# A change to a kernel

A Trainium2 kernel in Tile. Each change is traced through the code before it is run; then its result is given, and at the end why.

## The inputs

The reference program's inputs, by name, type and shape:

~~~text
x: float32 [4, 96, 56, 56]
L0_conv_w_qkv: float32 [144, 96]
L0_conv_w_proj: float32 [96, 48]
L0_conv_b_proj: float32 [96]
L1_conv_w_in: float32 [384, 96]
L1_conv_conv_w: float32 [192, 1, 3, 3]
L1_conv_conv_b: float32 [192]
L1_conv_x_proj_weight: float32 [8, 38, 192]
L1_conv_dt_projs_weight: float32 [8, 192, 6]
L1_conv_dt_projs_bias: float32 [8, 192]
L1_conv_A_logs: float32 [1536, 16]
L1_conv_Ds: float32 [1536]
L1_conv_ln_w: float32 [192]
L1_conv_ln_b: float32 [192]
L1_conv_w_out: float32 [96, 192]
L2_conv_w1: float32 [192, 96]
L2_conv_b1: float32 [192]
L2_conv_w2: float32 [96, 192]
L2_conv_b2: float32 [96]
L2_conv_ln_w: float32 [96]
L2_conv_ln_b: float32 [96]
L3_conv_in_proj_w: float32 [384, 96]
L3_conv_conv_w: float32 [192, 1, 3, 3]
L3_conv_conv_b: float32 [192]
L3_conv_x_proj_w: float32 [4, 38, 192]
L3_conv_dt_proj_w: float32 [4, 192, 6]
L3_conv_dt_proj_b: float32 [4, 192]
L3_conv_A_log: float32 [4, 192, 16]
L3_conv_Ds: float32 [4, 192]
L3_conv_ln_g: float32 [192]
L3_conv_ln_b: float32 [192]
L3_conv_c1_w: float32 [384, 192, 1, 1]
L3_conv_c1_b: float32 [384]
L3_conv_bn1_g: float32 [384]
L3_conv_bn1_b: float32 [384]
L3_conv_bn1_m: float32 [384]
L3_conv_bn1_v: float32 [384]
L3_conv_c2_w: float32 [384, 1, 3, 3]
L3_conv_c2_b: float32 [384]
L3_conv_bn2_g: float32 [384]
L3_conv_bn2_b: float32 [384]
L3_conv_bn2_m: float32 [384]
L3_conv_bn2_v: float32 [384]
L3_conv_c3_w: float32 [96, 384, 1, 1]
L3_conv_c3_b: float32 [96]
L3_conv_se1_w: float32 [48, 96]
L3_conv_se1_b: float32 [48]
L3_conv_se2_w: float32 [96, 48]
L3_conv_se2_b: float32 [96]
~~~

## The kernel

This version passes the check below. Parts that the changes do not touch are left out, as marked.

~~~python
from contextlib import ExitStack, contextmanager
import numpy as np
import concourse.bass as bass
import concourse.tile as tile
from concourse import mybir
from concourse.masks import make_identity
F32 = mybir.dt.float32
AF = mybir.ActivationFunctionType
ALU = mybir.AluOpType
AX = mybir.AxisListType
PSUM = bass.MemoryType.PSUM
DRAM = bass.MemoryType.DRAM
B, C, H, W = 4, 96, 56, 56
L = H * W
CH = 448
NCH = L // CH
HEADS, HD = 3, 16
DI, NS, R = 192, 16, 6
NB = DI // 64
NPAIR = B // 2
FF = 2 * DI
WIN = 7
KT = 112
NKT = L // KT
# ... lines 25 to 27 left out
def flat(t):
    return t.rearrange("p a b -> p (a b)")
# ... lines 30 to 32 left out
def spread(ap, n):
    p, c = ap.shape
    return ap.unsqueeze(1).to_broadcast([p, n, c])
@contextmanager
def in_order(tc):
    traced = tc.nc.cur_bb.bb.instructions
    first = traced[-1]
    yield
    start = next(k for k in reversed(range(len(traced))) if traced[k] is first) + 1
    last = {}
    for i in traced[start:]:
        if i.engine in last:
            tc.add_manual_dep(
                i, last[i.engine].name,
                mybir.DependencyInfo(mybir.DependencyClass.NoSync, mybir.DependencyReason.DATA),
                reason="in_order",
            )
        last[i.engine] = i
class Net:
    def __init__(self, ctx, tc, d):
        self.tc, self.nc, self.d = tc, tc.nc, d
        nc = self.nc
        cp = ctx.enter_context(tc.tile_pool(name="const", bufs=1))
        self.ident = cp.tile([128, 128], F32, name="ident")
# ... lines 57 to 59 left out
        self.eps = cp.tile([128, 1], F32, name="eps")
# ... lines 61 to 66 left out
    def group_norm(self, x, xn, sp, ps, tag):
        nc = self.nc
        st = sp.tile([C, NCH, 6], F32, name="gn_st")
        for c in range(NCH):
            nc.vector.bn_stats(st[:, c, :], x[:, c * CH : (c + 1) * CH])
        mv = sp.tile([C, 2], F32, name="gn_mv")
# ... lines 73 to 85 left out
        rs = sp.tile([C, 1], F32, name="gn_rs")
        nc.vector.reciprocal(rs, sd)
        nc.vector.tensor_scalar(xn, x, mg, rs, ALU.subtract, ALU.mult)
    def layer0(self, xin, xout):
        nc, tc = self.nc, self.tc
        scale = C ** -0.5
# ... lines 92 to 94 left out
        LEAD = 160
        pairs = (0, 1), (2, 3)
        with ExitStack() as cx:
            wp = cx.enter_context(tc.tile_pool(name="l0w", bufs=1))
            s1 = cx.enter_context(tc.tile_pool(name="l0b", bufs=1))
            ss = cx.enter_context(tc.tile_pool(name="l0s", bufs=2))
            psA = cx.enter_context(tc.tile_pool(name="l0pA", bufs=1, space=PSUM))
# ... lines 102 to 118 left out
            for b in range(B):
                x = s1.tile([128, L], F32, name="x", tag="qa", bufs=2)
                (nc.sync if b % 2 == 0 else nc.scalar).dma_start(x[:C], xin[b])
                xn = s1.tile([128, L], F32, name=f"xn{b}")
# ... lines 123 to 137 left out
            def project(h, c):
                if c == 0:
                    qas.append(s1.tile([128, L], F32, name="qa", bufs=2))
                    kas.append(s1.tile([128, L], F32, name="ka", bufs=2))
                cs = slice(c * CH, (c + 1) * CH)
# ... lines 143 to 195 left out
            def gathered(s):
                h, qc, t = s
                nk = n128[t][1]
                if t == 0:
                    sc["acc"] = psA.tile([128, 512], F32, name="acc")
                for bs in pairs:
                    for i, b in enumerate(bs):
                        nc.tensor.matmul(
                            sc["acc"][rows[b], :CH], va[:nk, t, h, b, :], sc[s, bs][:nk, i],
                            start=t == 0, stop=t == NT - 1,
                        )
            def finish(h, qc):
                cs = slice(qc * CH, (qc + 1) * CH)
                a = ss.tile([128, CH], F32, name="a")
                nc.vector.tensor_copy(a, sc["acc"][:, :CH])
# ... lines 211 to 224 left out
                xs = []
# ... lines 226 to 243 left out
            with in_order(tc):
                sc = {}
                ended = []
# ... lines 247 to 251 left out
                for n, u in enumerate(units[:LEAD]):
                    ps = []
                    for bs in pairs:
                        if places % 3 < 2:
                            p = psE.tile([128, 2, 512], F32, name="s")
                            two = [p[:, 0], p[:, 1]]
                            ps.append((bs[0], p))
                        else:
                            two = [bank() for _ in bs]
# ... lines 261 to 264 left out
                    for b, p in ps:
                        largest(u, b, p)
                    if ended:
                        into_row(*ended.pop())
                    if u[2] == NCH - 1:
                        of_tile(*u[:2])
                        ended.append(u[:2])
# ... lines 272 to 276 left out
                tiles = LEAD // NCH
                done = iter(())
# ... lines 279 to 282 left out
                for at in range(len(steps) + 1):
                    new = steps[at + 1] if at + 1 < len(steps) else None
                    old = steps[at - 1] if at > 0 else None
                    one_pair, other = pairs if at % 2 == 0 else pairs[::-1]
                    if new is not None and new[2] == 0:
                        q1 = (new[1] + 1) * CH
                        assert tiles - len(ended) >= new[0] * NT + -(-q1 // 128)
                    first = [b for b in other if at_u[b] < len(units)]
                    second = [b for b in one_pair[at // 2 % 2 :][:1] if at_u[b] < len(units)]
                    for bs, more in ((one_pair, first), (other, second)):
                        if new is not None:
                            weigh(new, bs)
                        ps = [bank() for _ in more]
                        for b, p in zip(more, ps):
# ... lines 297 to 299 left out
                        for b, p in zip(more, ps):
                            largest(units[at_u[b]], b, p)
                            at_u[b] += 1
                        if old is not None and (bs == one_pair) == bool(first):
                            gathered(old)
                            if old[2] == 0 and old[1] == 0:
                                h = old[0]
                                tag = {"tag": "xn0"} if h == HEADS - 1 else {}
                                aos.append(s1.tile([128, L], F32, name=f"ao{h}", **tag))
                            if old[2] == NT - 1:
                                done = finish(*old[:2])
                                next(done)
                    if ended:
                        into_row(*ended.pop(0))
                    if tiles < len(units) // NCH and min(at_u) >= (tiles + 1) * NCH:
                        t = divmod(tiles, NT)
                        of_tile(*t)
                        ended.append(t)
                        tiles += 1
                    next(done, None)
                    r = at - NCH * NT - 4
                    if r >= 0 and r % 6 == 0 and r < 6 * NCH:
                        project(2, r // 6)
                for _ in done:
                    pass
    def padded(self, pool):
        nc = self.nc
        two = [pool.tile([128, H + 2, W + 2], F32, name=f"xp{i}") for i in range(2)]
        for xp in two:
            nc.gpsimd.memset(xp[:, 0, :], 0.0)
            nc.gpsimd.memset(xp[:, H + 1, :], 0.0)
# ... lines 331 to 352 stand in the diff
                    p = ps.tile([128, 512], F32, name="d")
                    q = p[:, :CH].rearrange("p (h w) -> p h w", w=W)
                    for k in range(on_pe):
                        nc.tensor.matmul(q, old["dg"][:, k, :], tap(k), start=k == 0, stop=k == on_pe - 1)
                if now is not None:
                    now["fill"](c, now["xp"][:, 1 + 8 * c : 9 + 8 * c, 1 : W + 1])
                if old is not None:
# ... lines 360 to 365 stand in the diff
            {o: dram.tile([128, NB, L], F32, name=f"l1u{pr}{o}") for o in orders} for pr in range(NPAIR)
        ]
        xs = [dram.tile([C, L], F32, name=f"l1x{b}") for b in range(B)]
        with ExitStack() as cx:
            wp = cx.enter_context(tc.tile_pool(name="iw", bufs=1))
            sp = cx.enter_context(tc.tile_pool(name="ib", bufs=2))
            s1 = cx.enter_context(tc.tile_pool(name="i1", bufs=1))
            ss = cx.enter_context(tc.tile_pool(name="is", bufs=2))
            ps = cx.enter_context(tc.tile_pool(name="ip", bufs=4, space=PSUM))
            win = self.load(wp, "l1_win")
            cw = self.load(wp, "l1_cw")
            cb = self.load(wp, "l1_cb")
            two = self.padded(s1)
            xn = []
            for b in range(B):
                x = s1.tile([C, L], F32, name=f"xn{b}")
                (nc.sync if b % 2 == 0 else nc.scalar).dma_start(x, xin[b])
                xn.append(x)
            def normalise(b):
                self.group_norm(xn[b], xn[b], ss, ps, "p")
                nc.sync.dma_start(xs[b], xn[b])
            def tile_of(pr, j):
                kept = {}
                def fill(c, dst):
                    p = ps.tile([128, 512], F32, name="p")
                    for half in range(2):
                        nc.tensor.matmul(
                            p[64 * half : 64 * half + 64, :CH], win[:, 64 * j : 64 * j + 64],
                            xn[2 * pr + half][:, c * CH : (c + 1) * CH], start=True, stop=True,
                        )
                    nc.scalar.copy(dst, p[:, :CH].rearrange("p (h w) -> p h w", w=W))
                def cols(parts):
                    cv = kept["cv"]
                    if parts[0] == 0:
                        kept["t"] = sp.tile([128, W, H], F32, name="t", bufs=3)
                    for i in parts:
                        nc.scalar.copy(
                            kept["t"][:, 8 * i : 8 * i + 8, :], view(cv, 8 * i, [[1, 8], [W, H]])
                        )
                    if parts[-1] == NCH - 1:
                        nc.sync.dma_start(us[pr]["cols"][:, j, :], flat(kept["t"]))
                def ended(c, p):
                    if c == 0:
                        kept["cv"] = sp.tile([128, H, W], F32, name="cv")
                    nc.scalar.activation(
                        kept["cv"][:, 8 * c : 8 * c + 8, :], p, AF.Silu, bias=cb[:, j : j + 1]
                    )
                    if last:
                        last[0]((c,))
                    if c < NCH - 1:
                        return
                    cv = kept["cv"]
                    nc.sync.dma_start(us[pr]["rows"][:, j, :], flat(cv))
                    dup = s1.tile([128, H, 2 * W], F32, name="dup")
                    nc.gpsimd.tensor_copy(dup[:, :, 0:W], cv)
                    nc.gpsimd.tensor_copy(dup[:, :, W : 2 * W], cv)
                    for o, at in (("diag", 1), ("anti", -1)):
                        t = sp.tile([128, W, H], F32, name="t", bufs=3)
                        nc.gpsimd.tensor_copy(
                            t, view(dup, 0 if at > 0 else W, [[1, W], [2 * W + at, H]])
# ... lines 426 to 432 stand in the diff
                    normalise(b)
                self.convolve([tile_of(pr, j) for pr in range(NPAIR) for j in range(NB)], two, sp, ps)
                last[0](tuple(range(NCH)))
        return us, xs
    def scans(self, us, dram, ks):
        nc, tc = self.nc, self.tc
        ng = 4
        ngrp = NS // ng
        nk = len(ks)
        NT = 32
        NC = CH // NT
        NC2 = NC // 2
        twice = [o in ("diag", "anti") for o, _ in ks]
        ys = [dram.tile([B, (1 + t) * L, DI], F32, name=f"l1y{k}") for k, t in enumerate(twice)]
        with in_order(tc), ExitStack() as cx:
            wp = cx.enter_context(tc.tile_pool(name="sw", bufs=1))
            st1 = cx.enter_context(tc.tile_pool(name="sst", bufs=2))
            bp = cx.enter_context(tc.tile_pool(name="sbig", bufs=6))
            hp = cx.enter_context(tc.tile_pool(name="sh", bufs=6))
            p2 = cx.enter_context(tc.tile_pool(name="s2", bufs=2))
            pse = cx.enter_context(tc.tile_pool(name="spe", bufs=3, space=PSUM))
            pst = cx.enter_context(tc.tile_pool(name="spt", bufs=2, space=PSUM))
            psy = cx.enter_context(tc.tile_pool(name="spy", bufs=1, space=PSUM))
# ... lines 456 to 459 left out
            nc.vector.tensor_scalar(na, na, -1.0, None, ALU.mult)
            def wide():
                return pst.tile([128, 2, 512], F32, name="t")
            chunks = []
            for pr in range(NPAIR):
                for k, (o, rev) in enumerate(ks):
                    for i in range(NCH):
                        chunks.append(dict(
                            pr=pr, k=k, src=us[pr][o], rev=rev, i=i, c=NCH - 1 - i if rev else i,
                        ))
            states = {}
            def prepare(s):
                k, c = s["k"], s["c"]
                u = p2.tile([128, NB, CH], F32, name="u", bufs=3)
                nc.sync.dma_start(u, s["src"][:, :, c * CH : (c + 1) * CH])
                s["u"] = u
                yield
                yield
# ... lines 478 to 483 left out
                nc.scalar.copy(xd, p[:, :CH])
# ... lines 485 to 488 left out
                yield
# ... lines 490 to 495 left out
                yield
                yield
# ... lines 498 to 518 left out
            def fetch(s):
                g = len(s["bm"])
                t = bp.tile([128, ng, CH], F32, name="bm")
                for half in range(2):
                    row = s["bc"][half, g * ng : (g + 1) * ng, :]
                    nc.sync.dma_start(
                        t[64 * half : 64 * half + 64],
                        bass.AP(row.tensor, row.offset, [[0, 64], [CH, ng], [1, CH]]),
                    )
                s["bm"].append(t)
# ... lines 529 to 556 left out
            def turned(p, h):
                s, j, g = p
                t = wide()
                q = s["q", j, g]
                for c in range(NC2):
                    nc.tensor.transpose(
                        flat(t)[:, 128 * c : 128 * c + 128],
                        view(q, h * NC2 + c, [[NC, 128]]), self.ident,
                    )
                s["t", j, g, h] = t
# ... lines 567 to 571 left out
            def outputs(p, h):
# ... lines 573 to 617 left out
            coming = iter(())
            for at in range(len(pieces) + 1):
                p = pieces[at] if at < len(pieces) else None
                old = pieces[at - 1] if at > 0 else None
                new = pieces[at + 1] if at + 1 < len(pieces) else None
                turn = at % per
                if p is not None and turn == 0:
# ... lines 625 to 629 left out
                    coming = prepare(nxt) if nxt is not None else iter(())
# ... lines 631 to 670 left out
    def norm_rows(self, acc, lng, lnb, ss):
        nc = self.nc
        st = ss.tile([KT, 4, 6], F32, name="st")
        mv = ss.tile([KT, 4, 2], F32, name="mv")
        for i in range(4):
            nc.vector.bn_stats(st[:, i, :], acc[:, i, :])
            nc.vector.bn_aggr(mv[:, i, :], st[:, i, :])
        sd = ss.tile([KT, 4], F32, name="sd")
        nc.scalar.activation(sd, mv[:, :, 1], AF.Sqrt, bias=self.eps[:KT])
        rs = ss.tile([KT, 4], F32, name="rs")
        nc.vector.reciprocal(rs, sd)
        for i in range(4):
            nc.vector.tensor_scalar(
                acc[:, i, :], acc[:, i, :], mv[:, i, 0:1], rs[:, i : i + 1],
                ALU.subtract, ALU.mult,
            )
        nc.vector.tensor_tensor(acc, acc, spread(lng, 4), ALU.mult)
        nc.vector.tensor_tensor(acc, acc, spread(lnb, 4), ALU.add)
    def layer1(self, xin, xout, dram):
        nc, tc = self.nc, self.tc
        us, xs = self.into_scan(xin, dram, ("rows", "cols", "diag", "anti"))
        ks = [(o, rev) for two in (("rows", "cols"), ("diag", "anti")) for rev in (0, 1) for o in two]
        ys = self.scans(us, dram, ks)
        with ExitStack() as cx:
            wp = cx.enter_context(tc.tile_pool(name="ow", bufs=1))
            sp = cx.enter_context(tc.tile_pool(name="ob", bufs=2))
            ss = cx.enter_context(tc.tile_pool(name="os", bufs=3))
            ps = cx.enter_context(tc.tile_pool(name="op", bufs=3, space=PSUM))
            psz = cx.enter_context(tc.tile_pool(name="oz", bufs=2, space=PSUM))
            wz = wp.tile([C, DI], F32, name="wz")
            nc.sync.dma_start(wz, self.d["l1_win"][:, DI : 2 * DI])
            lng, lnb = (self.load_rows(wp, f"l1_{n}") for n in ("lnw", "lnb"))
# ... lines 703 to 712 left out
            four = [KT, 4, DI]
            for b in range(B):
                pr, half = divmod(b, 2)
                xn = sp.tile([C, L], F32, name="xn")
                nc.sync.dma_start(xn, xs[b])
                for t0 in range(0, NKT, 4):
                    cs = slice(t0 * KT, (t0 + 4) * KT)
                    u = ss.tile([128, NB, CH], F32, name="u")
                    nc.sync.dma_start(u, us[pr]["rows"][:, :, cs])
                    yk = []
                    for k, (o, rev) in enumerate(ks):
                        y = ss.tile(four, F32, name=f"y{k}", bufs=2)
                        src = ys[k][b]
# ... lines 726 to 747 left out
                    acc = yk[0]
# ... lines 749 to 753 left out
                    for i in range(4):
                        at = (t0 + i) * KT
# ... lines 756 to 761 left out
                        p = ps.tile([128, 512], F32, name="pn")
# ... lines 763 to 770 left out
                    p = ps.tile([128, 512], F32, name="pn")
# ... lines 772 to 777 left out
    def layer2(self, xin, xout):
        nc, tc = self.nc, self.tc
        with ExitStack() as cx:
            wp = cx.enter_context(tc.tile_pool(name="l2w", bufs=1))
            sp = cx.enter_context(tc.tile_pool(name="l2b", bufs=2))
            s1 = cx.enter_context(tc.tile_pool(name="l21", bufs=1))
            ss = cx.enter_context(tc.tile_pool(name="l2s", bufs=2))
# ... lines 785 to 787 left out
            w1, b1, w2, b2, lnw, lnb = (
# ... lines 789 to 795 left out
            for b in range(B):
# ... lines 797 to 802 left out
                for c in range(NCH):
                    cs = slice(c * CH, (c + 1) * CH)
# ... lines 805 to 826 left out
                    rs = ss.tile([C, CH], F32, name="rn")
# ... lines 828 to 841 left out
                for i in range(NKT):
                    t0, t1 = max(0, i - 4), min(NKT - 1, i + 4)
# ... lines 844 to 847 left out
                    qs = slice(i * KT, (i + 1) * KT)
# ... lines 849 to 873 left out
                    dg = ss.tile([KT, KT], F32, name="dg")
# ... lines 875 to 890 left out
                for c in range(NCH):
                    cs = slice(c * CH, (c + 1) * CH)
                    hid = ss.tile([C, 2, CH], F32, name="hid")
                    for a in range(2):
                        p = misc()
                        nc.tensor.matmul(
                            p[:C, :CH], w1[:, a * C : (a + 1) * C], enh[:, cs], start=True, stop=True
                        )
                        nc.scalar.activation(hid[:, a, :], p[:C, :CH], AF.Relu, bias=b1[:, a : a + 1])
# ... lines 900 to 903 left out
                    nc.vector.scalar_tensor_tensor(o, p[:C, :CH], b2, enh[:, cs], ALU.add, ALU.add)
                    nc.vector.tensor_tensor(o, o, x[:, cs], ALU.add)
                    nc.gpsimd.dma_start(xout[b][:, cs], o)
    def into_layer3(self, xin, dram):
        nc, tc = self.nc, self.tc
        xs = [dram.tile([C, L], F32, name=f"l3x{b}") for b in range(B)]
        us = {o: dram.tile([B, DI, L], F32, name=f"l3u{o}") for o in ("rows", "cols")}
        with ExitStack() as cx:
            wp = cx.enter_context(tc.tile_pool(name="iw", bufs=1))
            sp = cx.enter_context(tc.tile_pool(name="ib", bufs=2))
            s1 = cx.enter_context(tc.tile_pool(name="i1", bufs=1))
            ss = cx.enter_context(tc.tile_pool(name="is", bufs=2))
            ps = cx.enter_context(tc.tile_pool(name="ip", bufs=4, space=PSUM))
            win = self.load(wp, "l3_win")
            cw = self.load(wp, "l3_cw")
            cb = self.load(wp, "l3_cb")
            two = self.padded(s1)
            xn = []
            for b in range(B):
                x = s1.tile([C, L], F32, name=f"xn{b}")
                (nc.sync if b % 2 == 0 else nc.scalar).dma_start(x, xin[b])
                xn.append(x)
            def normalise(b):
                self.group_norm(xn[b], xn[b], ss, ps, "p")
                nc.sync.dma_start(xs[b], xn[b])
            def tile_of(pr, j):
                kept = {}
                def fill(c, dst):
                    p = ps.tile([128, 512], F32, name="p")
                    for half in range(2):
                        nc.tensor.matmul(
                            p[64 * half : 64 * half + 64, :CH], win[:, 64 * j : 64 * j + 64],
                            xn[2 * pr + half][:, c * CH : (c + 1) * CH], start=True, stop=True,
                        )
                    nc.scalar.copy(dst, p[:, :CH].rearrange("p (h w) -> p h w", w=W))
                def store(o, a):
                    for half in range(2):
                        nc.sync.dma_start(
                            us[o][2 * pr + half, 64 * j : 64 * j + 64, :],
                            flat(a[64 * half : 64 * half + 64]),
                        )
                def cols(parts):
                    cv = kept["cv"]
                    if parts[0] == 0:
                        kept["t"] = sp.tile([128, W, H], F32, name="t")
                    for i in parts:
                        nc.scalar.copy(
                            kept["t"][:, 8 * i : 8 * i + 8, :], view(cv, 8 * i, [[1, 8], [W, H]])
                        )
                    if parts[-1] == NCH - 1:
                        store("cols", kept["t"])
                def ended(c, p):
                    if c == 0:
                        kept["cv"] = sp.tile([128, H, W], F32, name="cv")
                    nc.scalar.activation(
                        kept["cv"][:, 8 * c : 8 * c + 8, :], p, AF.Silu, bias=cb[:, j : j + 1]
                    )
                    if last:
                        last[0]((c,))
# ... lines 963 to 969 stand in the diff
                    normalise(b)
                self.convolve([tile_of(pr, j) for pr in range(NPAIR) for j in range(NB)], two, sp, ps)
                last[0](tuple(range(NCH)))
        return xs, us
    def cumulative(self, us, dram):
        nc, tc = self.nc, self.tc
        NBK = 3
        TB = 31
        TW = NBK * TB
        TP = TW + 1
        nchk = (L + TW - 1) // TW
        ys = [dram.tile([B, L, DI], F32, name=f"l3y{k}") for k in range(4)]
        with in_order(tc), ExitStack() as cx:
            wp = cx.enter_context(tc.tile_pool(name="sw", bufs=1))
            p2 = cx.enter_context(tc.tile_pool(name="s2", bufs=2))
            big = cx.enter_context(tc.tile_pool(name="sbig", bufs=3))
            lntiny = wp.tile([128, 1], F32, name="lntiny")
            nc.vector.memset(lntiny, float(np.log(1e-12)))
            tera = wp.tile([96, 96], F32, name="tera")
            nc.vector.tensor_scalar(tera, self.ident[:96, :96], 1e12, None, ALU.mult)
            psz = cx.enter_context(tc.tile_pool(name="spz", bufs=1, space=PSUM))
            psq = cx.enter_context(tc.tile_pool(name="spq", bufs=2, space=PSUM))
            psm = cx.enter_context(tc.tile_pool(name="spm", bufs=1, space=PSUM))
# ... lines 993 to 1005 left out
            def prepare(ks, c):
                got = []
                for k in ks:
                    rev = k % 2
                    s0 = TW * c
                    tv = min(TW, L - s0)
                    t0 = L - s0 - tv if rev else s0
# ... lines 1013 to 1015 left out
                    src = us["rows" if k < 2 else "cols"]
                    for dh in range(2):
                        nc.sync.dma_start(
                            u[:, dh, :, off : off + tv],
                            src[:, 96 * dh : 96 * dh + 96, t0 : t0 + tv].rearrange("b d t -> d b t"),
                        )
                    got.append(dict(k=k, rev=rev, t0=t0, tv=tv, off=off, u=u))
                yield None
                yield None
                for s in got:
                    k, u = s["k"], s["u"]
                    p = misc()
                    for dh in range(2):
                        nc.tensor.matmul(
                            p[:32, : B * TP], xd[:, dh, k, :], u[:, dh].rearrange("p b t -> p (b t)"),
                            start=dh == 0, stop=dh == 1,
                        )
                    for b in range(B):
                        for dh in range(2):
# ... lines 1035 to 1084 left out
                nc.scalar.activation(
                    bt.rearrange("p h i n -> p (h i n)"), p[:, : 2 * NBK * NS], AF.Identity,
                    bias=rbias, scale=rmask,
# ... lines 1088 to 1091 left out
                for s in got:
# ... lines 1093 to 1099 left out
                    if c > 0:
                        old = tots[k]
# ... lines 1102 to 1142 left out
            coming = [iter(()), None]
# ... lines 1144 to 1178 left out
            def weights(st):
# ... lines 1180 to 1189 left out
                tr = tri[:, s["rev"], 0:TB].unsqueeze(1).to_broadcast([128, NS, TB])
# ... lines 1191 to 1219 left out
            def out(st):
# ... lines 1221 to 1227 left out
                nc.gpsimd.tensor_tensor(
                    view(y, 0, [[32, 3], [96, 2], [1, 32]]),
                    view(t, 0, [[512, 3], [256, 2], [1, 32]]), view(t, 32, [[512, 3], [256, 2], [1, 32]]),
                    ALU.add,
                )
                a, e = max(lo, s["off"]), min(lo + TB, s["off"] + s["tv"])
                at = s["t0"] + a - s["off"]
                for b in range(B):
                    nc.sync.dma_start(
                        ys[k][b, at : at + e - a, :], y[32 * b + a - lo : 32 * b + e - lo, :]
                    )
            todo = blocks()
            def draw():
                return [next(todo, None) for _ in range(2)]
            now, nxt = draw(), draw()
            for st in (*now, *nxt):
                zhalf(st, 0)
                zhalf(st, 1)
            for st in now:
                inverse(st)
            for st in now:
                phis(st)
            weights(now[0])
            into_sum(now[0])
            sums(now[0], 0)
            sums(now[0], 1)
            while now[0] is not None:
                third = draw()
                for i, st in enumerate(now):
                    coming_up = (now[1], nxt[0])[i]
# ... lines 1258 to 1260 left out
                    if coming_up is not None:
                        weights(coming_up)
# ... lines 1263 to 1273 left out
                    times(st, 3)
                    carry(st)
                    wide = tick()[1]
                    if third[i] is not None and not wide:
                        zhalf(third[i], 1)
                    if coming_up is not None:
                        sums(coming_up, 0)
                        sums(coming_up, 1)
                    if third[i] is not None and wide:
                        zhalf(third[i], 1)
                    tick()
                    out(st)
                now, nxt = nxt, third
        return ys
    def layer3(self, xin, xout, dram):
        nc, tc = self.nc, self.tc
        xs, us = self.into_layer3(xin, dram)
        ys = self.cumulative(us, dram)
        NM = FF // 128
# ... lines 1293 to 1304 stand in the diff
                nc.vector.tensor_tensor(dsum, dsum, ds[:, k, :], ALU.add)
            c1, c2, c3, c3b, se1, se1b, se2, se2b = (
                self.load(wp, f"l3_{n}") for n in ("c1", "c2", "c3", "c3b", "se1", "se1b", "se2", "se2b")
            )
            affine = []
            for n in ("bn1", "bn2"):
                bn = self.load(wp, f"l3_{n}")
                sc = wp.tile([128, NM], F32, name=f"{n}_sc")
                nc.scalar.activation(sc, bn[:, 4, :], AF.Sqrt, bias=self.eps)
                ri = wp.tile([128, NM], F32, name=f"{n}_ri")
                nc.vector.reciprocal(ri, sc)
                nc.vector.tensor_tensor(sc, ri, bn[:, 1, :], ALU.mult)
                sh = wp.tile([128, NM], F32, name=f"{n}_sh")
                nc.vector.tensor_tensor(sh, bn[:, 0, :], bn[:, 3, :], ALU.subtract)
                nc.vector.tensor_tensor(sh, sh, sc, ALU.mult)
# ... lines 1320 to 1403 stand in the diff
                nc.scalar.activation(gate, p[:C, 0:1], AF.Sigmoid, bias=se2b)
# ... lines 1405 to 1424 stand in the diff
        dram = ctx.enter_context(tc.tile_pool(name="dram", bufs=1, space=DRAM))
        x = [d["x"][b] for b in range(B)]
        for n in layers:
            if n == layers[-1]:
                xo = [d["out"][b] for b in range(B)]
            else:
                xo = [dram.tile([C, L], F32, name=f"x{n}{b}") for b in range(B)]
            if n % 2:
                (net.layer1 if n == 1 else net.layer3)(x, xo, dram)
            else:
                (net.layer0 if n == 0 else net.layer2)(x, xo)
            x = xo
def paired(a):
    a = a.reshape(NB, 64, *a.shape[1:]).swapaxes(0, 1)
    return np.concatenate([a, a], 0)
def constants():
    i = np.arange(C)
    group = (i[:, None] // 3 == i[None, :] // 3).astype(np.float32)
# ... lines 1443 to 1445 left out
    dy = 2 * (k // KT - 4) + k % KT // W - q // W
    dx = k % KT % W - q % W
# ... lines 1448 to 1456 left out
def layouts(inputs):
    f = {k: np.asarray(v) for k, v in inputs.items()}
    p0, p1, p2, p3 = "L0_conv_", "L1_conv_", "L2_conv_", "L3_conv_"
    d = {"x": f["x"].reshape(B, C, L)}
# ... lines 1461 to 1470 left out
    def scan_weights(lay, win, cw, cb, xp, dtw, dtb, alog, dsk):
        nk = xp.shape[0]
        d[lay + "_win"] = win.T
        d[lay + "_cw"] = paired(cw.reshape(DI, 9))
        d[lay + "_cb"] = paired(cb)
        a = np.zeros((2, 64, NB, nk, 2, 64), np.float32)
        t = xp.reshape(nk, R + 2 * NS, NB, 64).transpose(3, 2, 0, 1)
# ... lines 1478 to 1504 left out
    xp = f[p3 + "x_proj_w"].reshape(4, R + 2 * NS, 2, 96).transpose(3, 2, 0, 1)
# ... lines 1506 to 1525 left out
    for n, bias in (("bn1", "c1_b"), ("bn2", "c2_b")):
# ... lines 1527 to 1547 left out
~~~

## The check

Each version is built for the chip and then run in the instruction-level simulator with its race detector on. The run must end, and the outputs must be finite and agree with the reference within bounds. A version can fail by a data race, a semaphore race, a deadlock, NaN or inf, wrong values, a read of memory that it has not written, or a refusal by the build. The simulator fills memory that was never written with NaN and refuses most reads of bytes that still belong to an earlier tile. Tile gives a tile its slot at its first write; tiles of one tag take their slots in the order in which the code first writes them, while other ready work may be reordered; a deadlock over slots is found when the kernel is built.

## Change 1, to the kernel above

~~~diff
--- before.py
+++ after.py
@@ -331,22 +331,21 @@
             nc.gpsimd.memset(xp[:, 1 : H + 1, 0:1], 0.0)
             nc.gpsimd.memset(xp[:, 1 : H + 1, W + 1 : W + 2], 0.0)
         return two
-    def convolve(self, tiles, two, sp, ps):
+    def convolve(self, tiles, two, sp, ps, beside=lambda: None):
         nc = self.nc
-        on_pe = 4
         for j in range(len(tiles) + 1):
             now = tiles[j] if j < len(tiles) else None
             old = tiles[j - 1] if j > 0 else None
             if now is not None:
                 now["xp"] = two[j % 2]
-                dg = now["dg"] = sp.tile([128, on_pe, 128], F32, name="dg")
-                for k in range(on_pe):
+                dg = now["dg"] = sp.tile([128, 4, 128], F32, name="dg")
+                for k in range(now["on_pe"]):
                     nc.vector.tensor_scalar(
                         dg[:, k, :], self.ident, now["weights"][:, k : k + 1], None, ALU.mult
                     )
             for c in range(NCH):
                 if old is not None:
-                    xp, w = old["xp"], old["weights"]
+                    xp, w, on_pe = old["xp"], old["weights"], old["on_pe"]
                     def tap(k):
                         y = 8 * c + k // 3
                         return xp[:, y : y + 8, k % 3 : k % 3 + W]
@@ -360,6 +359,7 @@
                     for k in range(on_pe, 9):
                         nc.vector.scalar_tensor_tensor(q, tap(k), w[:, k : k + 1], q, ALU.mult, ALU.add)
                     old["ended"](c, q)
+                beside()
     def into_scan(self, xin, dram, orders):
         nc, tc = self.nc, self.tc
         us = [
@@ -426,7 +426,7 @@
                         )
                         nc.sync.dma_start(us[pr][o][:, j, :], flat(t))
                     last[:] = [cols]
-                return dict(weights=cw[:, j, :], fill=fill, ended=ended)
+                return dict(weights=cw[:, j, :], on_pe=4, fill=fill, ended=ended)
             with in_order(tc):
                 last = []
                 for b in range(B):
@@ -963,7 +963,7 @@
                     if c == NCH - 1:
                         store("rows", kept["cv"])
                         last[:] = [cols]
-                return dict(weights=cw[:, j, :], fill=fill, ended=ended)
+                return dict(weights=cw[:, j, :], on_pe=4, fill=fill, ended=ended)
             with in_order(tc):
                 last = []
                 for b in range(B):
@@ -1293,12 +1293,19 @@
         with ExitStack() as cx:
             wp = cx.enter_context(tc.tile_pool(name="ow", bufs=1))
             ga = cx.enter_context(tc.tile_pool(name="og", bufs=1))
-            ps = cx.enter_context(tc.tile_pool(name="op", bufs=3, space=PSUM))
+            sp = cx.enter_context(tc.tile_pool(name="ob", bufs=2))
+            s1 = cx.enter_context(tc.tile_pool(name="o1", bufs=1))
+            ss = cx.enter_context(tc.tile_pool(name="os", bufs=2))
+            ps = cx.enter_context(tc.tile_pool(name="op", bufs=2, space=PSUM))
             psz = cx.enter_context(tc.tile_pool(name="oz", bufs=1, space=PSUM))
-            psd = cx.enter_context(tc.tile_pool(name="od", bufs=3, space=PSUM))
+            pst = cx.enter_context(tc.tile_pool(name="ot", bufs=2, space=PSUM))
+            psd = cx.enter_context(tc.tile_pool(name="od", bufs=2, space=PSUM))
             wz = wp.tile([C, DI], F32, name="wz")
             nc.sync.dma_start(wz, self.d["l3_win"][:, DI : 2 * DI])
             lng, lnb, ds = (self.load_rows(wp, n) for n in ("l3_lnw", "l3_lnb", "l3_d"))
+            wg = wp.tile([C, DI], F32, name="wg")
+            nc.vector.tensor_tensor(wg, wz, lng[:C], ALU.mult)
+            nc.vector.tensor_tensor(wz, wz, lnb[:C], ALU.mult)
             dsum = wp.tile([KT, DI], F32, name="dsum")
             nc.vector.tensor_tensor(dsum, ds[:, 0, :], ds[:, 1, :], ALU.add)
             for k in (2, 3):
@@ -1320,84 +1327,138 @@
                 nc.vector.tensor_tensor(sh, sh, bn[:, 2, :], ALU.add)
                 affine.append((sc, sh))
             (s1c, s1h), (s2c, s2h) = affine
-            def gathered(b, g, sp, ss):
-                xn = sp.tile([C, L], F32, name="xn")
-                nc.sync.dma_start(xn, xs[b])
-                for t0 in range(0, NKT, 4):
-                    four = [KT, 4, DI]
-                    yk = []
-                    for k in range(4):
-                        y = ss.tile(four, F32, name=f"y{k}")
-                        if k < 2:
-                            src = ys[k][b, t0 * KT : (t0 + 4) * KT, :].rearrange("(t p) d -> p t d", p=KT)
-                            nc.sync.dma_start(y, src)
-                        else:
-                            for r in range(2):
-                                src = ys[k][b].rearrange("(w h) d -> w h d", h=H)[
-                                    :, 2 * t0 + r : 2 * t0 + r + 7 : 2, :
-                                ]
-                                nc.sync.dma_start(y[r * W : (r + 1) * W], src)
-                        yk.append(y)
-                    acc = yk[0]
-                    for k in (1, 2, 3):
-                        nc.vector.tensor_tensor(acc, acc, yk[k], ALU.add)
-                    nc.vector.tensor_tensor(acc, acc, spread(dsum, 4), ALU.add)
-                    self.norm_rows(acc, lng, lnb, ss)
-                    z = psz.tile([KT, 4, 256], F32, name="z")
+            gs = {}
+            four = [KT, 4, DI]
+            def fetch(b, c):
+                t0 = 4 * c
+                ys_ = []
+                for k in range(4):
+                    y = ss.tile(four, F32, name=f"y{k}")
+                    if k < 2:
+                        src = ys[k][b, t0 * KT : (t0 + 4) * KT, :].rearrange("(t p) d -> p t d", p=KT)
+                        nc.sync.dma_start(y, src)
+                    else:
+                        for r in range(2):
+                            src = ys[k][b].rearrange("(w h) d -> w h d", h=H)[
+                                :, 2 * t0 + r : 2 * t0 + r + 7 : 2, :
+                            ]
+                            nc.sync.dma_start(y[r * W : (r + 1) * W], src)
+                    ys_.append(y)
+                xn = ss.tile([C, CH], F32, name="xn")
+                nc.sync.dma_start(xn, xs[b][:, c * CH : (c + 1) * CH])
+                return dict(b=b, c=c, ys=ys_, xn=xn)
+            def added(q):
+                y = q["ys"]
+                nc.gpsimd.tensor_tensor(y[0], y[0], y[1], ALU.add)
+                nc.gpsimd.tensor_tensor(y[2], y[2], y[3], ALU.add)
+                nc.gpsimd.tensor_tensor(y[0], y[0], y[2], ALU.add)
+                nc.gpsimd.tensor_tensor(y[0], y[0], spread(dsum, 4), ALU.add)
+            def statistics(q):
+                acc = q["ys"][0]
+                st = ss.tile([KT, 4, 6], F32, name="st")
+                mv = q["mv"] = ss.tile([KT, 4, 2], F32, name="mv")
+                for i in range(4):
+                    nc.vector.bn_stats(st[:, i, :], acc[:, i, :])
+                    nc.vector.bn_aggr(mv[:, i, :], st[:, i, :])
+                rs = q["rs"] = ss.tile([KT, 4], F32, name="rs")
+                nc.scalar.activation(rs, mv[:, :, 1], AF.Sqrt, bias=self.eps[:KT])
+            def normalised(q):
+                acc, rs, mv = q["ys"][0], q["rs"], q["mv"]
+                z = q["z"] = psz.tile([KT, 4, 256], F32, name="z")
+                for i in range(4):
+                    nc.tensor.matmul(
+                        z[:, i, :DI], q["xn"][:, i * KT : (i + 1) * KT], wg, start=True, stop=True
+                    )
+                nc.vector.reciprocal(rs, rs)
+                nm = ss.tile([KT, 4], F32, name="nm")
+                nc.vector.scalar_tensor_tensor(nm, mv[:, :, 0], -1.0, rs, ALU.mult, ALU.mult)
+                for i in range(4):
+                    nc.scalar.activation(
+                        acc[:, i, :], acc[:, i, :], AF.Identity,
+                        bias=nm[:, i : i + 1], scale=rs[:, i : i + 1],
+                    )
+            def gated(q):
+                acc = q["ys"][0]
+                nc.vector.tensor_tensor(acc, acc, q["z"][:, :, :DI], ALU.mult)
+            def turned(q):
+                b, c, acc = q["b"], q["c"], q["ys"][0]
+                if c == 0:
+                    gs[b] = sp.tile([96, 2, L], F32, name="g")
+                for dh in range(2):
+                    p = pst.tile([128, 512], F32, name="tr")
+                    nc.tensor.matmul(
+                        p[:96, :CH], wz[:, 96 * dh : 96 * dh + 96], q["xn"], start=True, stop=False
+                    )
                     for i in range(4):
-                        at = (t0 + i) * KT
-                        nc.tensor.matmul(z[:, i, :DI], xn[:, at : at + KT], wz, start=True, stop=True)
-                    nc.vector.tensor_tensor(acc, acc, z[:, :, :DI], ALU.mult)
+                        nc.tensor.matmul(
+                            p[:96, i * KT : (i + 1) * KT], acc[:, i, 96 * dh : 96 * dh + 96],
+                            self.ident[:KT, :KT], start=False, stop=i == 3,
+                        )
+                    nc.scalar.copy(gs[b][:, dh, c * CH : (c + 1) * CH], p[:96, :CH])
+            def gathered(b):
+                qs = [fetch(b, 0), fetch(b, 1)]
+                added(qs[0])
+                for c in range(NCH + 1):
+                    if c < NCH:
+                        statistics(qs[c])
+                    if c > 0:
+                        turned(qs[c - 1])
+                    yield
+                    if c == NCH:
+                        return
+                    normalised(qs[c])
+                    if c + 1 < NCH:
+                        added(qs[c + 1])
+                    yield
+                    gated(qs[c])
+                    if c + 2 < NCH:
+                        qs.append(fetch(b, c + 2))
+                    yield
+            t2 = {}
+            def tile_of(b, m):
+                def fill(c, dst):
+                    p = ps.tile([128, 512], F32, name="pn")
                     for dh in range(2):
-                        p = ps.tile([128, 512], F32, name="pn")
-                        for i in range(4):
-                            nc.tensor.transpose(
-                                p[:96, i * KT : (i + 1) * KT], acc[:, i, 96 * dh : 96 * dh + 96],
-                                self.ident[:KT, :KT],
-                            )
-                        nc.scalar.copy(g[:, dh, t0 * KT : (t0 + 4) * KT], p[:96, : 4 * KT])
-            def bottleneck(b, g, sp, s1, ss):
-                x = s1.tile([C, L], F32, name="x")
-                nc.sync.dma_start(x, xin[b])
-                t2 = s1.tile([128, NM, L], F32, name="t2")
-                def tile_of(m):
-                    def fill(c, dst):
-                        p = ps.tile([128, 512], F32, name="pn")
-                        for dh in range(2):
-                            nc.tensor.matmul(
-                                p[:, :CH], c1[:, dh, m * 128 : (m + 1) * 128],
-                                g[:, dh, c * CH : (c + 1) * CH], start=dh == 0, stop=dh == 1,
-                            )
-                        nc.scalar.activation(
-                            dst, p[:, :CH].rearrange("p (h w) -> p h w", w=W),
-                            AF.Relu, bias=s1h[:, m : m + 1], scale=s1c[:, m : m + 1],
-                        )
-                    def ended(c, p):
-                        nc.scalar.activation(
-                            t2[:, m, c * CH : (c + 1) * CH], flat(p),
-                            AF.Relu, bias=s2h[:, m : m + 1], scale=s2c[:, m : m + 1],
-                        )
-                    return dict(weights=c2[:, m, :], fill=fill, ended=ended)
-                two = self.padded(s1)
-                with in_order(tc):
-                    self.convolve([tile_of(m) for m in range(NM)], two, sp, psd)
+                        nc.tensor.matmul(
+                            p[:, :CH], c1[:, dh, m * 128 : (m + 1) * 128],
+                            gs[b][:, dh, c * CH : (c + 1) * CH], start=dh == 0, stop=dh == 1,
+                        )
+                    nc.scalar.activation(
+                        dst, p[:, :CH].rearrange("p (h w) -> p h w", w=W),
+                        AF.Relu, bias=s1h[:, m : m + 1], scale=s1c[:, m : m + 1],
+                    )
+                def ended(c, p):
+                    if c == 0:
+                        t2[b, m] = s1.tile([128, L], F32, name=f"t2{m}")
+                    nc.scalar.activation(
+                        t2[b, m][:, c * CH : (c + 1) * CH], flat(p),
+                        AF.Relu, bias=s2h[:, m : m + 1], scale=s2c[:, m : m + 1],
+                    )
+                return dict(weights=c2[:, m, :], on_pe=(3, 2, 3)[m], fill=fill, ended=ended)
+            def closing(b):
                 t3 = s1.tile([C, L], F32, name="t3")
                 sums = ss.tile([C, NCH], F32, name="sums")
+                yield
                 for c in range(NCH):
                     cs = slice(c * CH, (c + 1) * CH)
                     p = ps.tile([128, 512], F32, name="pn")
                     for m in range(NM):
-                        nc.tensor.matmul(p[:C, :CH], c3[:, m, :], t2[:, m, cs], start=m == 0, stop=m == NM - 1)
+                        nc.tensor.matmul(
+                            p[:C, :CH], c3[:, m, :], t2[b, m][:, cs], start=m == 0, stop=m == NM - 1
+                        )
                     nc.scalar.activation(
                         t3[:, cs], p[:C, :CH], AF.Identity, bias=c3b, accum_out=sums[:, c : c + 1]
                     )
+                    yield
                 mean = ss.tile([C, 1], F32, name="mean")
                 nc.vector.tensor_reduce(mean, sums, AX.X, ALU.add)
                 nc.vector.tensor_scalar(mean, mean, 1.0 / L, None, ALU.mult)
+                yield
                 p = ps.tile([128, 512], F32, name="pn")
                 nc.tensor.matmul(p[: DI // 4, 0:1], se1, mean, start=True, stop=True)
                 h1 = ss.tile([DI // 4, 1], F32, name="h1")
                 nc.scalar.activation(h1, p[: DI // 4, 0:1], AF.Relu, bias=se1b)
+                yield
                 p = ps.tile([128, 512], F32, name="pn")
                 nc.tensor.matmul(p[:C, 0:1], se2, h1, start=True, stop=True)
                 gate = ss.tile([C, 1], F32, name="gate")
@@ -1405,20 +1466,29 @@
                 nc.vector.tensor_scalar(gate, gate, 1.0, None, ALU.add)
                 for c in range(NCH):
                     cs = slice(c * CH, (c + 1) * CH)
-                    o = ss.tile([C, CH], F32, name="o")
-                    nc.vector.scalar_tensor_tensor(o, t3[:, cs], gate, x[:, cs], ALU.mult, ALU.add)
+                    o = ss.tile([C, CH], F32, name="o", bufs=3)
+                    nc.sync.dma_start(o, xin[b][:, cs])
+                    yield
+                    nc.vector.scalar_tensor_tensor(o, t3[:, cs], gate, o, ALU.mult, ALU.add)
                     nc.gpsimd.dma_start(xout[b][:, cs], o)
-            for b in range(B):
-                g = ga.tile([96, 2, L], F32, name="g")
-                with ExitStack() as c2x:
-                    sp = c2x.enter_context(tc.tile_pool(name="ob", bufs=1))
-                    ss = c2x.enter_context(tc.tile_pool(name="os", bufs=3))
-                    gathered(b, g, sp, ss)
-                with ExitStack() as c2x:
-                    sp = c2x.enter_context(tc.tile_pool(name="tb", bufs=2))
-                    s1 = c2x.enter_context(tc.tile_pool(name="t1", bufs=1))
-                    ss = c2x.enter_context(tc.tile_pool(name="ts", bufs=3))
-                    bottleneck(b, g, sp, s1, ss)
+            two = self.padded(s1)
+            work = [iter(()), iter(())]
+            turn = [0]
+            def beside():
+                b, r = divmod(turn[0], NM * NCH)
+                if r == 0:
+                    work[0] = gathered(b + 1) if b + 1 < B else iter(())
+                    work[1] = closing(b - 1) if b > 0 else iter(())
+                turn[0] += 1
+                for w in work[::-1]:
+                    next(w, None)
+            with in_order(tc):
+                for _ in gathered(0):
+                    pass
+                self.convolve([tile_of(b, m) for b in range(B) for m in range(NM)], two, sp, psd, beside)
+                for w in work:
+                    for _ in w:
+                        pass
 def network(tc, d, layers=(0, 1, 2, 3)):
     with ExitStack() as ctx:
         net = Net(ctx, tc, d)
~~~

### Trace

1. Hunks in order.
- `convolve` gains `beside`, called once per `c`; `on_pe` now comes per tile; `dg` stays [128, 4, 128].
- `into_scan` and `into_layer3` return `on_pe=4`.
- layer3 pools: `ob` (2), `o1` (1), `os` (2), with PSUM `op` 2, `oz` 1, `ot` 2, `od` 2. New tile `wg`; `wz` is overwritten.
- `gathered` is split into `fetch`, `added`, `statistics`, `normalised`, `gated` and `turned`, driven by a generator. `g` moves to `sp`, `t2` becomes three tags, and `bottleneck` becomes `tile_of` plus `closing`.
- The closing loop loads `xin` into `o` (bufs=3). The batch loop becomes one `convolve` over 12 tiles, with `beside` and `work`.

2. Other users of `convolve`. With `on_pe=4` they run the same taps, and the default `beside` does nothing. For layer3, `(3, 2, 3)[m]` writes planes 0..2, 0..1 and 0..2 of `dg`; the PE reads `range(on_pe)` of the old tile, so only written planes are read. `on_pe` is rebound from `old` at each `c` before its uses. Closed.

3. PSUM space. `z` is 4·256·4 = 4096 B, 2 banks. `pn` 2 + `z` 2 + `tr` 2 + `d` 2 = 8 banks, exactly full. In `z`, two single-matmul groups share a bank; a second `start=True` clears bits and not data, as the Trainium skill's PSUM page states, and neither group accumulates afterwards. Fits.

4. SBUF space. `g` 2·25088, `dg` 4096, padded 26912, `t2` 37632, `t3` 12544, `y` 24576, `xn` 3584 and `o` 5376 give 164896 B. Weights visible in `wp` add about 11 KB. This leaves roughly 30 KB below the usable 208 KiB, less the constants, part of which are left out. No refusal shows.

5. Algebra. Before: `(n*lng + lnb) * z`, with `z = xn.T @ wz`. After: `wg = wz*lng` is written before `wz` becomes `wz*lnb`. `gated` gives `n * (xn.T @ wg)`, and `turned` adds `wz.T @ xn`. Shapes: lhsT [96, 96], rhs [96, 448], output [96, 448]; then lhsT [112, 96], rhs identity [112, 112] into columns of the same bank with `start=False`. The first matmul covers all 448 columns and sets their bits, so the four later ones add. `nm = -mean*rs` with Identity gives `(acc-mean)*rs`. The values agree.

6. Operands. GpSimd's `added` touches only SBUF. `gated` has one PSUM input, `z`. The ACT scale and bias are [112, 1] slices of SBUF. Legal.

7. Is there a slot cycle on `y`? `fetch(b, c+2)` is traced in the segment before `turned(qs[c])`, whose PE matmuls end the life of `ys[0]` of chunk c. SP waits there; `turned(qs[c])` needs `acc`, the `xn` that was fetched earlier, and a `tr` slot freed by an earlier ACT copy. None of these comes from later SP work. No cycle.

8. Is there a slot cycle on `t20`? `closing(b-1)` first runs at r=0 and only yields. It handles chunk 0 at r=1, chunk 5 at r=6 and chunk 6 at r=7. At r=7 (`old` = (b,0), c=0), `ended` writes the new `t2[b, 0]` on ACT before `beside` issues chunk 6's matmul, which reads `t2[b-1, 0]`. ACT therefore waits for a PE matmul traced later. On PE, only the d group and the fill matmuls stand before it; the fill's ACT evacuation precedes `ended`, and chunk 6's `pn` slot comes from r=6 users already evacuated on ACT. PE proceeds and ACT is released. This is a stall only. Chunk c of `t2[b-1, 2]` is written at turn c and read at turn c+1, so it is present.

9. `closing` length. Yields: 1 + 7 + 1 + 1 + 7 = 17, and an 18th `next` finishes it, at r=17 of 0..20. The last batch starts at turn 84 (j=12), gets 7 calls, and the final `for w in work` drains it. Complete.

10. `gathered` length. Is it finished before `work[0]` is replaced? `NM = FF // 128` = 384/128 = 3 and `NCH` = 7, so `r` runs 0..20 and each generator gets 21 calls. The segments are:
- call 1: fetches, `added(0)`, `statistics(0)`;
- call 2: `normalised(0)`, `added(1)`;
- call 3: `gated(0)`, fetch 2;
- call 4: `statistics(1)`, `turned(0)`;
- middle, call 10: `statistics(3)`, `turned(2)`;
- call 19: `statistics(6)`, `turned(5)`;
- call 20: `normalised(6)`;
- call 21: `gated(6)`, then `yield`.

`turned(qs[6])` sits in the c = 7 trip, before its own `yield`, so it needs call 22.

11. Who could make call 22? `gathered(1)` starts at turn 0 (j=0, c=0), since `beside()` runs even when `old` is None. Its call 21 is turn 20 (j=2, c=6). At turn 21, `divmod(21, 21)` = (1, 0), and `work[0] = gathered(b + 1)` drops the suspended generator before any `next`. The tail loop drains only what `work` holds at the end. The same happens to `gathered(2)` at turn 42 and to `gathered(3)` at turn 63, where `iter(())` replaces it. Only `gathered(0)` is exhausted, by its own `for` loop.

12. What is read. `gs[1]` is first written by `turned(0)` at call 4, and receives columns 0..2687 over both halves. Columns 2688..3135 have no writer. At j=3, c=6, `fill` of tile (1, 0) runs `gs[b][:, dh, c * CH : (c + 1) * CH]` with c=6, that is [2688, 3136). That PE matmul reads bytes the tile never received: fresh NaN, or the leftovers of an earlier tile in that space. For `gs[2]`, reusing batch 0's slot, the bytes are batch 0's. Tracing order does not matter, as the writing instruction does not exist.

13. Remaining places. `two` alternates by j across batches, and the halo written by `padded` is never overwritten, as fills write rows 1..56 and columns 1..56. The `o` load precedes its in-place use, and `yield` separates them in the traced order. `t3` of the next batch is first written after the previous `closing` ended. Nothing more is found.

14. Weighing. The build looks sound on space, legality and slot order. One fault stands and is certain on every schedule: the seventh chunk of `g` for batches 1, 2 and 3 is never produced, yet `fill` consumes it. It is first met as a read of unwritten or foreign bytes; NaN or wrong values would be its later consequence. The forecast is a failed check by such a read.

Verdict before the run: it reads memory that it has not written, or goes out of bounds (chance of passing: 3 in 100).

### Result

The version read memory that it had not written, or went out of bounds.

~~~text
RuntimeError: Attempt to read data for sbuf tensor g_187734 (id: 11797) accessed memory that's potentially conflicting with
  - cm_184484 (line 1065, 
~~~

## Trying a fix

Steps 10 to 12 found this: g_187734 is likely gs[1], whose columns 2688 to 3135 had no writer. Line 1065 belongs to cm_184484, likely a tile of cumulative that held those bytes. The message is cut before any reading instruction.

~~~diff
--- before.py
+++ after.py
@@ -1414,5 +1414,6 @@
                     if c + 2 < NCH:
                         qs.append(fetch(b, c + 2))
-                    yield
+                    if c + 1 < NCH:
+                        yield
             t2 = {}
             def tile_of(b, m):
~~~

Call 21 now runs gated(qs[6]) and then turned(qs[6]), at turn 20, 41 or 62, before the next batch's first fill. All seven chunks of g get a writer. Its matmuls wait only for earlier DVE work and earlier copies out of tr, so no slot cycle appears, and no space is added. The remaining risk is a fault in later batches that the stopped run never reached, such as wrong values or a race. Chance of passing: 90 in 100.

The patched version passed the check.

The run confirms that the build accepts the added instructions and that the outputs agree; the patched version was not run on a chip. The patch cures the fault: the missing write now exists, and the change keeps its interleaving. It gives up one pause, since `gated(qs[6])` and `turned(qs[6])` now share a call. `beside` could instead drain `work[0]` before replacing it. That `cm` belongs to `cumulative` rests on left-out lines.

## Why change 1 failed

The deciding rule, that most reads of bytes that still belong to an earlier tile are refused, comes from the check; the count of calls comes from the code. Before the change, `gathered` was a plain function: it filled all of `g` before `bottleneck` read any of it. A chip would be harmed: no instruction writes that chunk, so stale bytes enter the matmul (not run).

The trace in hindsight. The forecast was right. Step 10 decided it by counting 22 needed calls, and steps 11 and 12 followed the dropped call to the unwritten columns. Step 4 is off in one number: "roughly 30 KB" should be about 36 KB, since about 208 KiB less 164896 B leaves about 48,000 B, less about 11 KB of weights; its conclusion holds. That step leaned on partly unseen constants. The failing run already settled its space doubt and the slot-cycle doubts of steps 7 and 8, because the build produced a program that ran. The trace named no second fault, and the run of the patched version showed none. The late read of chunk 6 that step 8 called a stall is still there in the patched version, which passed with it.

To carry over. When a loop advances a generator a fixed number of times and then replaces it, count its yields, including the trailing trip of a pipelined loop, against the calls made. Check that what follows the last served yield writes nothing that is read later.
